# A change to a kernel

A Trainium2 kernel in raw Bass. Each change is traced through the code before it is run; then its result is given, and at the end why.

## The inputs

The reference program's inputs, by name, type and shape:

~~~text
x: float32 [16, 64, 256]
ctx_768: float32 [16, 1024, 192]
L0_xattn_Wq: float32 [256, 256]
L0_xattn_bq: float32 [256]
L0_xattn_Wk: float32 [256, 192]
L0_xattn_bk: float32 [256]
L0_xattn_Wv: float32 [256, 192]
L0_xattn_bv: float32 [256]
L0_attn_w_qkv: float32 [256, 768]
L0_attn_ln_w: float32 [256]
L0_attn_w_proj: float32 [256, 256]
L0_ffn_gate_w: float32 [8, 256]
L0_ffn_w1: float32 [8, 256, 704]
L0_ffn_w2: float32 [8, 704, 256]
L0_ffn_w3: float32 [8, 256, 704]
L0_ffn_sw1: float32 [256, 384]
L0_ffn_sw2: float32 [384, 256]
L0_ffn_sw3: float32 [256, 384]
L1_xattn_Wq: float32 [256, 256]
L1_xattn_bq: float32 [256]
L1_xattn_Wkv: float32 [512, 192]
L1_xattn_bkv: float32 [512]
L1_xattn_Wo: float32 [256, 256]
L1_xattn_bo: float32 [256]
L1_attn_attention_mask: int32 [4, 512]
L1_attn_ln_attn_g: float32 [256]
L1_attn_ln_attn_b: float32 [256]
L1_attn_Wq: float32 [256, 256]
L1_attn_bq: float32 [256]
L1_attn_Wk: float32 [256, 256]
L1_attn_bk: float32 [256]
L1_attn_Wv: float32 [256, 256]
L1_attn_bv: float32 [256]
L1_attn_ln_conv_g: float32 [256]
L1_attn_ln_conv_b: float32 [256]
L1_attn_conv_w: float32 [256, 64, 4]
L1_attn_conv_b: float32 [256]
L1_attn_ln_boom_g: float32 [256]
L1_attn_ln_boom_b: float32 [256]
L1_attn_Wb: float32 [1024, 256]
L1_attn_bb: float32 [1024]
L1_attn_Wu: float32 [256, 1024]
L1_attn_bu: float32 [256]
L1_ffn_router_W: float32 [256, 8]
L1_ffn_router_b: float32 [8]
L1_ffn_W1: float32 [8, 256, 1024]
L1_ffn_b1: float32 [8, 1024]
L1_ffn_W2: float32 [8, 1024, 256]
L1_ffn_b2: float32 [8, 256]
L2_xattn_Wq: float32 [256, 512]
L2_xattn_Wk: float32 [192, 512]
L2_xattn_Wv: float32 [192, 512]
L2_xattn_Wo: float32 [512, 256]
L2_xattn_bo: float32 [256]
L2_attn_theta_log: float32 [128]
L2_attn_nu_log: float32 [128]
L2_attn_gamma_log: float32 [128]
L2_attn_B_re: float32 [128, 256]
L2_attn_B_im: float32 [128, 256]
L2_attn_C_re: float32 [256, 128]
L2_attn_C_im: float32 [256, 128]
L2_attn_D: float32 [256]
L2_ffn_Wg: float32 [256, 8]
L2_ffn_bg: float32 [8]
L2_ffn_W1: float32 [8, 256, 1024]
L2_ffn_W2: float32 [8, 256, 1024]
L2_ffn_W3: float32 [8, 1024, 256]
L3_xattn_Wq: float32 [256, 512]
L3_xattn_Wk: float32 [192, 512]
L3_xattn_Wv: float32 [192, 512]
L3_xattn_Wo: float32 [512, 256]
L3_xattn_bo: float32 [256]
L3_attn_in_proj_w: float32 [256, 1024]
L3_attn_conv_w: float32 [512, 1, 3]
L3_attn_conv_b: float32 [512]
L3_attn_x_proj_w: float32 [512, 544]
L3_attn_dt_proj_w: float32 [512, 512]
L3_attn_dt_proj_b: float32 [512]
L3_attn_out_proj_w: float32 [512, 256]
L3_attn_A_log: float32 [512, 16]
L3_attn_D_param: float32 [512]
L3_ffn_k0: bool [512, 1024]
L3_ffn_k1: bool [1024, 1024]
L3_ffn_k2: bool [1024, 256]
L3_ffn_s0: float32 []
L3_ffn_s1: float32 []
L3_ffn_s2: float32 []
~~~

## The kernel

This version passes the check below. Parts that the changes do not touch are left out, as marked.

~~~python
import concourse.bass as bass
from concourse import mybir
from contextlib import ExitStack
F32 = mybir.dt.float32
F32R = mybir.dt.float32r
U8 = mybir.dt.uint8
I32 = mybir.dt.int32
ALU = mybir.AluOpType
ACT = mybir.ActivationFunctionType
AX = mybir.AxisListType
P = 128
B, S, D = 16, 64, 256
# ... lines 13 to 15 left out
SK, CC = 1024, 192
C1 = CC - P
KT = SK // P
HALF = 512
HT = NT // 2
# ... lines 21 to 23 left out
class Chip:
    SEMS = 36
    def __init__(self, nc):
# ... lines 27 to 46 left out
        self.keys_in = [nc.alloc_semaphore(f"keys_in_{n}") for n in range(4)]
        self.context_in = [nc.alloc_semaphore(f"context_in_{n}") for n in range(4)]
# ... lines 49 to 63 left out
class Stage:
    def __init__(self, chip):
        self.chip, self.nc = chip, chip.nc
# ... lines 67 to 76 left out
    def sbuf(self, *shape, dtype=F32):
        self.chip.names = n = self.chip.names + 1
        return self.stack.enter_context(self.nc.sbuf_tensor(f"buf{n}", list(shape), dtype))
    def psum(self, *shape):
        self.chip.names = n = self.chip.names + 1
        return self.stack.enter_context(self.nc.psum_tensor(f"acc{n}", list(shape), F32))
    def sems(self, n):
        return [self.mine.pop() for _ in range(n)]
# ... lines 85 to 94 left out
    def __init__(self, eng, sem, base=0):
        self.eng, self.sem, self.base, self.n = eng, sem, base, 0
# ... lines 97 to 101 left out
    def __init__(self, chip, st, src, twice=False, ahead=False):
        self.src, self.twice, self.n, self.ahead = src, twice, chip.norm, ahead
# ... lines 104 to 142 left out
        self.chip, self.statistics, self.keep, self.tiles = chip, statistics, keep, tiles
        self.links = 0
        self.rooted, self.inverted, self.normed, self.turned = st.sems(4)
        chip.normed_tiles = tiles
# ... lines 147 to 185 left out
class FirstHalf:
    def __init__(self, chip, st, statistics, keep, dst, banks):
        self.chip, self.statistics, self.keep, self.dst, self.banks = chip, statistics, keep, dst, banks
        self.scaled, self.by_act, self.by_dve, self.turned = st.sems(4)
        chip.normed_tiles = HT
# ... lines 191 to 197 left out
    def on_vector(self, dve, measure):
        n, src = self.chip.norm, self.statistics.src
# ... lines 200 to 208 left out
    def on_scalar(self, act):
        n, src = self.chip.norm, self.statistics.src
# ... lines 211 to 234 left out
        self.chip, self.landed = chip, landed
    def one_tile(self, dve, c, X, j):
        chip, n = self.chip, self.chip.norm
# ... lines 238 to 269 left out
        self.loads = [(self.x_part[:, :, :], w["L3_attn_x_proj_wT"]), (self.dt[:, :, :], w["L3_attn_dt_proj_w"])]
        self.filled, self.copied, self.kept = chip.step_filled, chip.step_copied, chip.step_kept
# ... lines 272 to 289 left out
    for _ in range(n):
# ... lines 291 to 307 left out
def normed_jobs(chip, src, keep, dst, ident, jobs, loads=(), gain=None, twice=False, sets=(), setup=None, early=None,
                at=None, then=None, nbanks=4, also=None, stats=None, own=None, each_half=None, rest_at=None, ahead=None, both=False):
    nc = chip.nc
    n = chip.norm
    first, chip.normed_tiles = chip.normed_tiles, 0
    late, chip.late = chip.late, None
# ... lines 314 to 346 left out
        for _, _, _, on, _ in jobs:
# ... lines 348 to 492 left out
def matmul_jobs(chip, jobs, loads, setup=None, nbanks=6, then=None, stats=None, twice=False, ahead=(), also=None, first=None,
                between=None):
    nc = chip.nc
    with Stage(chip) as st:
# ... lines 497 to 501 left out
        for _, _, on, _ in jobs:
# ... lines 503 to 533 left out
        def _(act):
            for dst, src in loads[1::2]:
                act.dma_start(dst, src).then_inc(loaded, 16)
            if loads:
                act.wait_ge(loaded, 16 * len(loads))
# ... lines 539 to 549 left out
        def _(dve):
            if loads:
                dve.wait_ge(loaded, 16 * len(loads))
# ... lines 553 to 576 left out
def copy_out(dst):
    def write(eng, acc):
        return eng.copy(dst, acc) if is_scalar_engine(eng) else eng.tensor_copy(dst, acc)
    return write
def is_scalar_engine(eng):
    return eng.engine == mybir.EngineType.Activation
def halves(h):
    return slice(h * HALF, (h + 1) * HALF)
# ... lines 585 to 589 left out
        self.chip = chip
# ... lines 591 to 594 left out
        self.loads = [(self.par[:, n:n + 1], w["L2_attn_" + x]) for n, x in enumerate(("theta_log", "nu_log", "gamma_log"))
                      ] + [(self.restart[:, :], w["L2_attn_restart"].partition_broadcast(P))]
# ... lines 597 to 599 left out
        chip, par = self.chip, self.par
# ... lines 601 to 611 left out
        for part in (6.28125, 0.0019350051879882812, 3.0199e-07):
# ... lines 613 to 645 left out
def lru(chip, X, xn, xnT, ident, w, front, ahead):
# ... lines 647 to 649 left out
    with ExitStack() as es:
# ... lines 651 to 655 left out
        part, drive = [sb(P, HALF) for _ in range(4)], [sb(P, HALF) for _ in range(2)]
# ... lines 657 to 661 left out
        def recurrence(st, turned, banks, features, act_steps, statistics, next_norm):
            driven, steps, turned_back, read_out, added = st.sems(5)
            out = [turned[n % 2][n // 2] for n in range(4)]
            def on_pe(pe):
# ... lines 666 to 675 left out
                for j in range(NT):
                    if j % 4 == 0:
                        pe.wait_ge(turned_back, j // 4 + 1)
                    if j >= 4:
                        pe.wait_ge(added, j - 3)
# ... lines 681 to 686 left out
                pe.wait_ge(added, 5)
            def on_dve(dve):
# ... lines 689 to 714 left out
                for j in range(NT):
                    dve.wait_ge(read_out, j + 1)
                    dve.tensor_tensor(X[:, j, :], X[:, j, :], out[j % 4][:, 0:D], ALU.add).then_inc(added, 1)
                    dve.wait_ge(added, j + 1)
# ... lines 719 to 725 left out
        normed_jobs(chip, X, xn, xnT, ident, [],
                    loads=[(Cre[:, :], w["C_re"]), (Cim[:, :], w["C_im"]), (Dd[:, :, :], w["D"])],
# ... lines 728 to 744 left out
        chip.names = n = chip.names + 1
# ... lines 746 to 752 left out
def binary_mlp(chip, X, xn, xnT, ident, w, front, ahead):
# ... lines 754 to 756 left out
    with ExitStack() as es:
# ... lines 758 to 767 left out
        def mlp(st, turned, banks, features, act_steps, statistics, next_norm):
            (scaled, x_split, filled, evicted, rounded, split_by_dve, split_by_pool, bits_by_act, bits_by_dve,
             finished, stored) = st.sems(11)
# ... lines 771 to 879 left out
        normed_jobs(chip, X, xn, x_upper, ident, [],
                    loads=[(sc[:, n:n + 1], w[f"s{n}"].partition_broadcast(P)) for n in range(3)],
# ... lines 882 to 886 left out
def conv_pool_mlp(chip, X, xn, xnT, ident, w, front, ahead):
# ... lines 888 to 891 left out
    with ExitStack() as es:
# ... lines 893 to 898 left out
        with ExitStack() as inner:
# ... lines 900 to 906 left out
            def convolved(st, turned, banks, features, act_steps, statistics, next_norm):
                biased, filled, summed = st.sems(3)
# ... lines 909 to 932 left out
            normed_jobs(chip, X, H, lambda c, h: hp[:, c, h * 8:h * 8 + 8, PAD:], ident, [],
                        loads=[(W[:, n, :, :], w["W" + x]) for n, x in enumerate("qkv")] +
# ... lines 935 to 938 left out
        def pooled(st, turned, banks, features, act_steps, statistics, next_norm):
# ... lines 940 to 943 left out
            projected, evicted, queries_pooled, keyed, keys_pooled, valued, added = st.sems(7)
# ... lines 945 to 981 left out
            def on_dve(dve):
# ... lines 983 to 1000 left out
                def by_values(j):
# ... lines 1002 to 1004 left out
                    if j >= 2:
                        dve.wait_ge(added, j - 1)
# ... lines 1007 to 1009 left out
                    dve.tensor_tensor(H[:, j, :], H[:, j, :], t_sb[j % 2][:, :], ALU.add).then_inc(added, 1)
                    dve.wait_ge(added, j + 1)
# ... lines 1012 to 1027 left out
        normed_jobs(chip, H, xn, aT, ident, [], gain=gains[:, 1], stats=H, ahead=xn, own=pooled,
                    then={"act": lambda act, done: work["act"](act)})
# ... lines 1030 to 1039 left out
        normed_jobs(chip, H, xn, aT, ident, jobs, gain=gains[:, 2], rest_at=2, own=add_bias)
# ... lines 1041 to 1049 left out
        matmul_jobs(chip, jobs, [], stats=X, ahead=ahead)
E = 8
def peeled(eng, n, first=1, last=0):
# ... lines 1053 to 1059 left out
def gate_products(chip, X, xn, xnT, ident, gate, gate_bias, logits, loads):
    jobs = []
    for j in range(NT):
        def write(eng, acc, j=j):
# ... lines 1064 to 1067 left out
    normed_jobs(chip, X, xn, xnT, ident, jobs, loads=loads, both=True, then={"dve": lambda dve, done: chip.wait_far(dve)})
class Choice:
# ... lines 1070 to 1074 left out
        self.hit, self.rest, self.ex, self.place = (sb(P, NT, E) for _ in range(4))
        self.part, self.top, self.best = sb(P, K, NT, E), sb(P, NT), sb(P, NT)
    def choose(self, c, dve, descending):
        wide = [P, NT, E]
        for k in range(self.K):
            left = self.logits[:, :, :]
            if k:
                c.link(dve.scalar_tensor_tensor(out=self.rest[:, :, :], in0=self.picks[:, 0, :, :], scalar=-3.0e38,
                                                in1=left, op0=ALU.mult, op1=ALU.add))
                left = self.rest[:, :, :]
# ... lines 1085 to 1110 left out
    def rows(self, c, dve, row):
        wide = [P, self.K, NT, E]
        c.link(dve.tensor_tensor(self.part[:, :, :, :], self.picks[:, :, :, :],
                                 self.place[:, :, :].unsqueeze(1).broadcast_to(wide), ALU.mult))
        c.link(dve.tensor_reduce(row[:, :, :].rearrange("p k j -> p (k j)"),
                                 self.part[:, :, :, :].rearrange("p k j e -> p (k j) e"), AX.X, ALU.add))
    def shift(self, dve):
        return dve.tensor_tensor(self.rest[:, :, :], self.logits[:, :, :],
                                 self.top[:, :].unsqueeze(2).broadcast_to([P, NT, E]), ALU.subtract)
    def exponent(self, act):
        return act.activation(self.ex[:, :, :], self.rest[:, :, :], ACT.Exp)
    def weigh(self, c, dve, scale, over_all):
        K = self.K
        wide = [P, K, NT, E]
        c.link(dve.tensor_tensor(self.part[:, :, :, :], self.picks[:, :, :, :],
                                 self.ex[:, :, :].unsqueeze(1).broadcast_to(wide), ALU.mult))
        c.link(dve.tensor_reduce(scale[:, :, :].rearrange("p k j -> p (k j)"),
                                 self.part[:, :, :, :].rearrange("p k j e -> p (k j) e"), AX.X, ALU.add))
# ... lines 1129 to 1142 left out
def routed_experts(chip, X, xn, xnT, ident, logits, K, tables, width, gated, loads_of, ahead, shared=None, step=None):
# ... lines 1144 to 1149 left out
    RING = 4
    with ExitStack() as es:
# ... lines 1152 to 1184 left out
        with Stage(chip) as st:
# ... lines 1186 to 1201 left out
            up_in, down_in, row_in, written = st.sems(2), st.sems(2), st.sems(2), st.sems(2)
            steps, ranked, numbered, placed, tabled, shifted, exp_done = st.sems(7)
# ... lines 1204 to 1207 left out
            (padded, turned, taken_ready, up_filled, silu_done, hid_ready, down_filled, given_ready,
             rest_filled, rest_done, first_added, added, earlier_written, all_written) = st.sems(14)
# ... lines 1210 to 1233 left out
            def _(sync):
# ... lines 1235 to 1241 left out
                def weights(n, i, x):
# ... lines 1243 to 1245 left out
                    for dst, src in to_up:
                        sync.dma_start(dst, src).then_inc(up_in[x], 16)
                    if bias:
                        wait_past(sync, hid_ready, (n - 1) * M)
                        for dst, src in to_bias:
                            sync.dma_start(dst, src).then_inc(chip.up_bias_in[x], 16)
                    wait_past(sync, given_ready if bias else down_filled, n - 1)
                    for dst, src in to_down:
                        sync.dma_start(dst, src).then_inc(down_in[x], 16)
# ... lines 1255 to 1279 left out
                if step:
                    sync.wait_ge(step.kept, 4 * 16)
# ... lines 1282 to 1302 left out
            def _(pe):
# ... lines 1304 to 1381 left out
                pe.wait_ge(added, 2)
# ... lines 1383 to 1437 left out
            def _(dve):
# ... lines 1439 to 1502 left out
                def measure(j):
                    dve.wait_ge(*landed(j))
                    dve.scalar_tensor_tensor(out=X[:, j, :], in0=back[:, j, :], scalar=scale[:, 0, j:j + 1],
                                             in1=X[:, j, :], op0=ALU.mult, op1=ALU.add).then_inc(added, 1)
                    dve.wait_ge(added, j + 1)
# ... lines 1508 to 1548 left out
        routed_experts(chip, X, xn, xnT, ident, logits, 1, tables, 1024, False, loads_of, ahead, step=chip.step_parts)
# ... lines 1550 to 1555 left out
        self.chip, self.w = chip, w
# ... lines 1557 to 1563 left out
def capacity_experts(chip, X, xn, xnT, ident, w, front, ahead):
# ... lines 1565 to 1571 left out
    RING = 4
    with ExitStack() as es:
# ... lines 1574 to 1601 left out
        with Stage(chip) as st:
# ... lines 1603 to 1615 left out
            up_in, down_in, row_in, written, written_early = (st.sems(2) for _ in range(5))
            scattered, gathered = chip.slots_scattered, chip.slots_gathered
            (turned, taken_ready, up_filled, silu_done, hid_ready, down_filled, out_ready, turned_back, given_ready,
             added, steps, ranked, numbered, placed, found, shifted, exp_done) = st.sems(17)
# ... lines 1620 to 1674 left out
            def _(pe):
# ... lines 1676 to 1740 left out
                pe.wait_ge(added, NT + 2)
# ... lines 1742 to 1776 left out
            def _(dve):
# ... lines 1778 to 1783 left out
                def add_early():
                    for j in range(NT):
                        if j % 4 == 0:
                            dve.wait_ge(chip.slots_gathered_early[j // 4], 64)
                        dve.scalar_tensor_tensor(out=X[:, j, :], in0=back_early[:, j, :], scalar=scale[:, 1, j:j + 1],
                                                 in1=X[:, j, :], op0=ALU.mult, op1=ALU.add).then_inc(added, 1)
                def measure(j):
                    dve.wait_ge(*landed(j))
                    dve.wait_ge(added, NT + j)
                    dve.scalar_tensor_tensor(out=X[:, j, :], in0=back[:, j, :], scalar=scale[:, 0, j:j + 1],
                                             in1=X[:, j, :], op0=ALU.mult, op1=ALU.add).then_inc(added, 1)
                    dve.wait_ge(added, NT + j + 1)
# ... lines 1796 to 1826 left out
                        dve.wait_ge(silu_done, n + 1)
                        dve.tensor_tensor(hid[:, m, :], sil[:, n % RING, :], acc_up[n % RING][:, 1, 0:CAP], ALU.mult
                                          ).then_inc(hid_ready, 1)
                        if e and m == 2:
                            give_out(e - 1)
                give_out(E - 1)
                add_early()
                next_norm.on_vector(dve, measure)
def one_head_xattn_front(chip, w):
    Wq, bq = front_views(chip, (DC, D), (DC,))
    return (Wq, bq), [(Wq[:, :, :], w["Wq"]), (bq, w["bq"])]
# ... lines 1838 to 1843 stand in the diff
        ct0, ct1 = [[sb(P, SK) for _ in range(2)] for _ in range(RING)], [[sb(P, HALF) for _ in range(2)] for _ in range(RING)]
        q0, q1, of_bias = sb(P, T), sb(P, T), sb(P, PAIRS)
        weights = QueryWeights(chip, sb, front)
        out0, out1 = sb(P, D), sb(C1 + 1, D)
        def load_keys(sync, p):
            for x in range(2):
                b, r = 2 * p + x, p % RING
                sync.dma_start(ct0[r][x][:, :], w["ctxT"][b, 0:P]).then_inc(chip.keys_in[r], 16)
                for h in range(2):
                    sync.dma_start(ct1[r][x][h * C1:h * C1 + C1, :], w["ctxT"][b, P:CC, halves(h)]
                                   ).then_inc(chip.keys_in[r], 16)
        def load_context(sync, p):
            for x in range(2):
                sync.dma_start(ctx[p % RING][x][:, :, :], w["ctx"][2 * p + x]).then_inc(chip.context_in[p % RING], 16)
        def load_first(sync):
            chip.load_far(sync, [(out0[:, :], w["Wv"][0:P]), (out1[0:C1, :], w["Wv"][P:CC]), (out1[C1:C1 + 1, :], w["bv"])])
        def load_pairs(*pairs):
            def load(sync):
                for p in pairs:
                    load_keys(sync, p)
# ... lines 1864 to 1883 left out
                        then={"dve": lambda dve, done: chip.wait_far(dve)})
        with Stage(chip) as st:
            probs = [st.sbuf(P, SK) for _ in range(2)]
            probsT = [st.sbuf(P, KT, P) for _ in range(2)]
            mixed = st.sbuf(P, CC)
            m0, m1 = st.sbuf(P, P), st.sbuf(C1 + 1, P)
            negmax, shift, total, inverse = (st.sbuf(P, PAIRS) for _ in range(4))
            acc_s = [st.psum(P, SK) for _ in range(2)]
            acc_t = st.psum(P, KT, P)
            acc_m = st.psum(P, HALF)
# ... lines 1894 to 1900 stand in the diff
            block = st.block()
            @block.sync
            def _(sync):
# ... lines 1904 to 1920 stand in the diff
                        for x in range(2):
                            b, to = 2 * p + x, slice(x * S, x * S + S)
                            pe.matmul(s[to, halves(h)], q0[:, b * S:b * S + S], ct0[r][x][:, halves(h)],
                                      start=True, stop=False)
                    for h in range(2):
                        for x in range(2):
                            b, to, at = 2 * p + x, slice(x * S, x * S + S), slice(h * C1, h * C1 + C1)
                            ins = pe.matmul(s[to, halves(h)], q1[at, b * S:b * S + S], ct1[r][x][at, :],
                                            start=False, stop=True)
                    ins.then_inc(scored, 1)
                def turn_mixed(p):
                    pe.wait_ge(mixed_ready, p + 1)
                    pe.transpose(acc_m0, mixed[:, 0:P], ident[:, :])
                    pe.transpose(acc_m1, mixed[:, P:CC], ident[:, :]).then_inc(mixed_turned, 1)
                def turn(p):
                    pe.wait_ge(exp_done, p + 1)
                    if p:
                        pe.wait_ge(turned_copied, p)
                    for k in range(KT):
                        ins = pe.transpose(acc_t[:, k, :], probs[p % 2][:, tile(k)], ident[:, :])
                    ins.then_inc(turned, 1)
                def output(p):
                    pe.wait_ge(mixed_copied, p + 1)
                    if p == 0:
                        pe.wait_ge(ones_ready, 1)
                    if p:
                        pe.wait_ge(added, p)
                    pe.matmul(acc_y[:, 0:D], m0[:, :], out0[:, :], start=True, stop=False)
                    pe.matmul(acc_y[:, 0:D], m1[:, :], out1[:, :], start=False, stop=True).then_inc(y_filled, 1)
                def mix(p):
                    r = p % RING
                    pe.wait_ge(chip.context_in[r], 32 * (p // RING) + 32)
                    pe.wait_ge(turned_copied, p + 1)
                    if p:
                        pe.wait_ge(mixed_copied, p)
                    for k in range(KT):
                        for x in range(2):
                            to = slice(x * S, x * S + S)
                            ins = pe.matmul(acc_o[to, :], probsT[p % 2][:, k, to], ctx[r][x][:, k, :],
# ... lines 1960 to 1965 left out
                        pe.wait_ge(exp_done, PAIRS - 1)
                        next_norm.turn(pe, lambda c, j: first_features[:, c, tile(j)])
                    if i >= 3:
                        turn_mixed(i - 3)
                    if 1 <= i <= PAIRS:
                        turn(i - 1)
                    if i >= 3:
                        output(i - 3)
                    if 2 <= i <= PAIRS + 1:
                        mix(i - 2)
                idle_products(chip, pe, acc_s[1], 4)
# ... lines 1977 to 1982 stand in the diff
            def _(act):
                chip.phases.sines(act)
                def exponent(p):
                    act.wait_ge(shift_ready, p + 1)
                    if p >= 2:
                        act.wait_ge(turned, p - 1)
                    act.activation(probs[p % 2][:, :], acc_s[p % 2][:, :], ACT.Exp, bias=shift[:, p:p + 1],
                                   accum_out=total[:, p:p + 1]).then_inc(exp_done, 1)
                def keep_mixed(p):
                    act.wait_ge(mixed_turned, p + 1)
                    if p:
                        act.wait_ge(y_filled, p)
                    act.copy(m0[:, :], acc_m0)
                    act.copy(m1[0:C1, :], acc_m1).then_inc(mixed_copied, 1)
# ... lines 1997 to 2002 stand in the diff
                next_norm.wait_normed(act)
                statistics.root(act)
            @block.vector
            def _(dve):
                def largest(p):
                    v = slice(p, p + 1)
                    dve.wait_ge(scored, p + 1)
                    dve.tensor_reduce(negmax[:, v], acc_s[p % 2][:, :], AX.X, ALU.max, negate=True).then_inc(max_ready, 1)
                    dve.wait_ge(max_ready, p + 1)
                    dve.scalar_tensor_tensor(out=shift[:, v], in0=negmax[:, v], scalar=of_bias[:, v], in1=of_bias[:, v],
                                             op0=ALU.subtract, op1=ALU.add).then_inc(shift_ready, 1)
                def keep(p):
# ... lines 2015 to 2017 left out
                    dve.tensor_copy(probsT[p % 2][:, :, :], acc_t[:, :, :]).then_inc(turned_copied, 1)
                def scale(p):
                    v = slice(p, p + 1)
                    dve.reciprocal(inverse[:, v], total[:, v]).then_inc(inverse_ready, 1)
                    dve.wait_ge(inverse_ready, p + 1)
                    dve.wait_ge(mixed_filled, p + 1)
                    if p:
                        dve.wait_ge(mixed_turned, p)
                    dve.tensor_scalar(mixed[:, :], acc_o, inverse[:, v], None, ALU.mult).then_inc(mixed_ready, 1)
                def add(p):
                    dve.wait_ge(y_filled, p + 1)
                    dve.tensor_tensor(X[:, p, :], X[:, p, :], acc_y[:, 0:D], ALU.add).then_inc(added, 1)
                    dve.wait_ge(added, p + 1)
# ... lines 2031 to 2036 stand in the diff
                        keep(i - 1)
                    if i >= 3:
                        add(i - 3)
                    if 2 <= i <= PAIRS + 1:
                        dve.wait_ge(exp_done, i - 1)
                        scale(i - 2)
                statistics.close(dve)
class QueryWeights:
    def __init__(self, chip, sb, front):
        self.chip = chip
# ... lines 2047 to 2050 left out
    def loads(self, w):
# ... lines 2052 to 2079 left out
def load_tokens(chip, X, ident, w, load_first, load_later, weights):
    with Stage(chip) as st:
        spread, filled, phases_in = st.sems(3)
        acc_whole, acc_rest = st.psum(P, DC, 2 * P), st.psum(P, HALF)
        acc_row, acc_bias = acc_rest[:, 0:D], acc_rest[:, D:D + DC + 1]
        zeroed, eps_set, ident_in = st.sems(3)
        x_in = st.sems(4)
# ... lines 2087 to 2102 left out
        def _(act):
            for to, source in chip.phases.loads:
                act.dma_start(to, source).then_inc(phases_in, 16)
            act.wait_ge(phases_in, 16 * len(chip.phases.loads))
# ... lines 2107 to 2119 left out
        def _(sync):
# ... lines 2121 to 2124 left out
            for to, source in chip.first_loads + weights.loads(w):
# ... lines 2126 to 2131 left out
def attend_eight(chip, X, xn, xnT, q0, q1, Wv0, Wv1, Wo, bias, first, w, ident, ahead):
# ... lines 2133 to 2137 left out
    with Stage(chip) as st:
        ct0, ct1, ctx = [first[0], st.sbuf(P, SK)], [first[1], st.sbuf(P, HALF)], [first[2], st.sbuf(P, KT, CC)]
# ... lines 2140 to 2151 left out
        keys_in, ctx_in = st.sems(2), st.sems(2)
        (scored, part_most, most_ready, most_turned, top_ready, top_spread, spread_copied, shifted, exp_done, adding,
         partial_ready, summed, inverse_ready, mixed, mixed_copied, values_filled, values_ready, y_filled, added,
         biased, ones_ready) = st.sems(21)
# ... lines 2156 to 2162 left out
        def _(sync):
            st.clear_other_set(sync)
            chip.load_far(sync, ahead)
            for b in range(1, B):
                x = b % 2
                if b >= 2:
                    sync.wait_ge(scored, 4 * b - 4)
                sync.dma_start(ct0[x][:, :], w["ctxT"][b, 0:P]).then_inc(keys_in[x], 16)
                for h in range(2):
                    sync.dma_start(ct1[x][h * C1:h * C1 + C1, :], w["ctxT"][b, P:CC, halves(h)]
                                   ).then_inc(keys_in[x], 16)
                if b >= 2:
                    sync.wait_ge(mixed, 2 * b - 2)
                sync.dma_start(ctx[x][:, :, :], w["ctx"][b]).then_inc(ctx_in[x], 16)
# ... lines 2177 to 2200 left out
        def _(pe):
            def scores(p):
# ... lines 2203 to 2205 left out
                elif y == 0:
                    pe.wait_ge(keys_in[x], 48 * ((b - 1) // 2) + 48)
                for n in range(KT):
                    if p and n % 4 == 0:
                        pe.wait_ge(shifted, 2 * p - 1 + n // 4)
                    pe.matmul(acc_s[:, n, :], ct0[x][:, tile(key_tile(n))], q0[:, b, 4 * y:4 * y + 4, :],
                              start=(n % 2 == 0), stop=False)
                for n in range(2):
                    for i in range(2):
                        for h in range(2):
                            at, k = slice(h * C1, h * C1 + C1), 2 * n + i
                            ins = pe.matmul(acc_s[:, 4 * n + 2 * h + i, :], ct1[x][at, tile(k)],
                                            q1[at, b, 4 * y:4 * y + 4, :], start=False, stop=(i == 1))
                    ins.then_inc(scored, 1)
# ... lines 2220 to 2231 left out
            def mix_wide(p, following):
# ... lines 2233 to 2237 left out
                if p:
                    pe.wait_ge(mixed_copied, p)
                for n in range(KT):
# ... lines 2241 to 2246 left out
                    pe.matmul(acc_m[:, 0:ROWS], ctx[x][:, key_tile(n), 0:P], probsT[y][:, n, :], start=(n == 0),
                              stop=(n == KT - 1))
            def mix_rest(p):
                x, y = p // 2 % 2, p % 2
                for n in range(KT):
                    for s in range(2):
                        ins = pe.matmul(acc_m[s * C1:s * C1 + C1, 2 * P:3 * P], ctx[x][:, key_tile(n), P:CC],
# ... lines 2254 to 2268 left out
            def project_values(g):
                pe.wait_ge(mixed_copied, 4 * g + 4)
                if g:
                    pe.wait_ge(added, g)
                for i in range(HEADS // 2):
                    for s in range(2):
                        pe.matmul(acc_v[s * C1:s * C1 + C1, i, :], Wv0[:, i, s * C1:s * C1 + C1],
# ... lines 2276 to 2280 left out
            def project_out(g):
# ... lines 2282 to 2284 left out
                ins.then_inc(y_filled, 1)
# ... lines 2286 to 2311 left out
        def _(act):
# ... lines 2313 to 2321 left out
            def keep(p):
# ... lines 2323 to 2328 left out
                act.copy(m1[g % 2][:, 2 * e:2 * e + 2, at:at + S],
                         acc_m[:, 2 * P:3 * P].rearrange("p (h s) -> p h s", s=S)).then_inc(mixed_copied, 1)
# ... lines 2331 to 2344 left out
        def _(dve):
            def find_most(p):
                for n in range(2):
                    dve.wait_ge(scored, 2 * p + n + 1)
# ... lines 2349 to 2371 left out
            def add(g):
                if g == 0:
                    dve.wait_ge(biased, 1)
                dve.wait_ge(y_filled, g + 1)
                dve.tensor_tensor(X[:, g, :], X[:, g, :], acc_y, ALU.add).then_inc(added, 1)
                dve.wait_ge(added, g + 1)
# ... lines 2378 to 2394 left out
def eight_head_xattn(chip, X, xn, xnT, ident, w, Wq, ahead):
# ... lines 2396 to 2398 left out
    with ExitStack() as es:
# ... lines 2400 to 2402 left out
        ct0, ct1, ctx = sb(P, SK), sb(P, HALF), sb(P, KT, CC)
        def first_batch(sync):
            sync.dma_start(ct0[:, :], w["ctxT"][0, 0:P]).then_inc(chip.first_keys_in, 16)
            for h in range(2):
                sync.dma_start(ct1[h * C1:h * C1 + C1, :], w["ctxT"][0, P:CC, halves(h)]).then_inc(chip.first_keys_in, 16)
            sync.dma_start(ctx[:, :, :], w["ctx"][0]).then_inc(chip.first_context_in, 16)
            chip.first_keys += 3
            chip.first_contexts += 1
        with ExitStack() as inner:
# ... lines 2412 to 2423 left out
            normed_jobs(chip, X, xn, xnT, ident, jobs,
                        loads=[(WkT[:, :, :], w["WkT"]), (Wv0[:, :, :], w["Wv0"]), (Wv1[:, :, :], w["Wv1"]),
# ... lines 2426 to 2428 left out
            for i in range(MC):
                for t, qd in enumerate((q0, q1)):
                    for h in range(2):
                        for e in range(2):
                            at = slice(e * DH, e * DH + DH)
                            def write(eng, acc, qd=qd, n=2 * i + e, h=h):
                                dst = qd[:, 8 * h:8 * h + 8, n, :]
                                src = acc.rearrange("p (b s) -> p b s", s=S)
                                return eng.copy(dst, src) if is_scalar_engine(eng) else eng.tensor_copy(dst, src)
# ... lines 2438 to 2440 left out
        attend_eight(chip, X, xn, xnT, q0, q1, Wv0, Wv1, Wo, bias, (ct0, ct1, ctx), w, ident, ahead)
# ... lines 2442 to 2444 left out
def sixteen_head_xattn(chip, X, xn, xnT, ident, w, front, ahead):
# ... lines 2446 to 2450 left out
    UNITS = 4
    HT = KT // 2
    with ExitStack() as es:
# ... lines 2454 to 2460 left out
        def first_batch(sync):
            sync.dma_start(first_ct0[:, :], w["ctxT"][0, 0:P]).then_inc(chip.first_keys_in, 16)
            for g in range(2):
                sync.dma_start(first_ct1[g * C1:g * C1 + C1, :], w["ctxT"][0, P:CC]).then_inc(chip.first_keys_in, 16)
# ... lines 2465 to 2469 left out
        for h in range(2):
            for m in range(DC):
                def write(eng, acc, m=m, h=h):
                    src = acc.rearrange("p (b s) -> p b s", s=S)
                    for t in range(2):
                        dst = a[:, 8 * h:8 * h + 8, m, t, :]
                        if is_scalar_engine(eng):
                            ins = eng.activation(dst, src, ACT.Identity, bias=shift[:, m, t:t + 1], scale=side[:, t:t + 1])
                        else:
                            ins = eng.tensor_scalar(dst, src, bq[:, m:m + 1], side[:, t:t + 1], ALU.add, ALU.mult)
# ... lines 2480 to 2482 left out
        normed_jobs(chip, X, xn, xnT, ident, jobs,
                    loads=[(Wk0[:, :], w["Wk"][0:P]), (Wkv1[0:C1, :], w["Wk"][P:CC]),
                           (Wv0[:, :], w["Wv"][0:P]), (Wkv1[C1:P, :], w["Wv"][P:CC]), (Wo[:, :, :], w["Wo"]),
# ... lines 2486 to 2488 left out
        with Stage(chip) as st:
            ct0, ct1 = [first_ct0, st.sbuf(P, SK)], [first_ct1, st.sbuf(P, SK)]
# ... lines 2491 to 2495 left out
            low, gap, factor, part = st.sbuf(P, UNITS), st.sbuf(P, 2, UNITS), st.sbuf(P, 2, UNITS), st.sbuf(P, 2, UNITS)
# ... lines 2497 to 2500 left out
            acc_t = [st.psum(P, HT, P) for _ in range(2)]
# ... lines 2502 to 2504 left out
            ctx_in = st.sems(2)
            (scored, max_ready, exp_done, turned, copied_by_dve, copied_by_act, mixed, low_ready, gap_ready, factor_ready,
             part_ready, whole_ready, inverse_ready, weight_ready, spread_ready, spread_turned, scale_ready, scaled_ready,
             both_ready, mixed_ready, y_filled, added, kv_filled, kv_ready, biased) = st.sems(25)
            statistics = Statistics(chip, st, X, twice=True)
            block = st.block()
            first_banks = [acc_k[:, :], acc_t[0].rearrange("p k r -> p (k r)"), acc_t[1].rearrange("p k r -> p (k r)"),
# ... lines 2512 to 2517 left out
            def _(sync):
                st.clear_other_set(sync)
                chip.load_far(sync, ahead)
                for b in range(1, B):
# ... lines 2522 to 2524 left out
                    sync.dma_start(ct0[x][:, :], w["ctxT"][b, 0:P]).then_inc(ctx_in[x], 16)
                    for g in range(2):
                        sync.dma_start(ct1[x][g * C1:g * C1 + C1, :], w["ctxT"][b, P:CC]).then_inc(ctx_in[x], 16)
                chip.wait_far(sync)
            @block.gpsimd
            def _(pool):
# ... lines 2531 to 2534 left out
                for q in range(QUADS):
# ... lines 2536 to 2539 left out
                    pool.tensor_tensor(part[:, :, :], factor[:, :, :], total[:, x, :, :], ALU.mult).then_inc(part_ready, 1)
                    pool.wait_ge(part_ready, q + 1)
                    pool.tensor_tensor(whole[:, :], part[:, 0, :], part[:, 1, :], ALU.add).then_inc(whole_ready, 1)
# ... lines 2543 to 2553 left out
            def _(pe):
# ... lines 2555 to 2562 left out
                def project(n):
# ... lines 2564 to 2571 left out
                    pe.matmul(keys, Wkv1[0:C1, tile(j // 2)], ct1[x][0:C1, halves(j % 2)], start=True, stop=False)
                    for t in range(2):
                        pe.matmul(values[:, t * D:(t + 1) * D], ct1[x][C1:P, tile(2 * j + t)], Wkv1[C1:P, :],
                                  start=(t == 0), stop=False)
                    for t in range(2):
                        ins = pe.matmul(values[:, t * D:(t + 1) * D], ct0[x][:, tile(2 * j + t)], Wv0[:, :],
                                        start=False, stop=(t == 1))
                    ins.then_inc(kv_filled, 1)
                    pe.matmul(keys, Wk0[:, tile(j // 2)], ct0[x][:, halves(j % 2)], start=False, stop=True
                              ).then_inc(kv_filled, 1)
                def scores(s):
# ... lines 2583 to 2589 left out
                    for i in range(UNITS):
                        at = slice(32 * i, 32 * i + 32)
                        pe.matmul(acc_s[i][:, :], a[at, b, c, :, :], kT[b % 2][at, c, halves(h)], start=True, stop=True
                                  ).then_inc(scored, 1)
                def turn(s, i):
# ... lines 2595 to 2601 left out
                    for k in range(HT):
                        ins = pe.transpose(acc_t[i % 2][:, k, :], probs[s % 2][:, i, tile(k)], ident[:, :])
                    ins.then_inc(turned, 1)
                def mix(s):
# ... lines 2606 to 2611 left out
                    if s >= 9 and s % 8 == 1:
                        pe.wait_ge(added, s // 8)
# ... lines 2614 to 2627 left out
                def output(g):
                    pe.wait_ge(mixed_ready, 4 * g + 4)
                    for c in range(DC):
                        ins = pe.matmul(acc_y, mT[g % 2][:, c, :], Wo[:, c, :], start=(c == 0), stop=(c == DC - 1))
                    ins.then_inc(y_filled, 1)
# ... lines 2633 to 2653 left out
            def _(act):
                def project_out(n):
                    b, j = n // 2 // PER_BATCH, n // 2 % PER_BATCH
                    act.wait_ge(kv_filled, n + 1)
                    if n % 2:
                        if j == 0 and b >= 2:
                            act.wait_ge(scored, UNITS * PER_BATCH * (b - 1))
# ... lines 2661 to 2679 left out
                def keep_last(s):
# ... lines 2681 to 2683 left out
                    act.copy(probsT[:, s % 2, 3, :, :], acc_t[1][:, :, :]).then_inc(copied_by_act, 1)
# ... lines 2685 to 2699 left out
            def _(dve):
                def largest(s, i):
                    dve.wait_ge(scored, UNITS * s + i + 1)
# ... lines 2703 to 2710 left out
                def keep(s, i):
# ... lines 2712 to 2714 left out
                    dve.tensor_copy(probsT[:, s % 2, i, :, :], acc_t[i % 2][:, :, :]).then_inc(copied_by_dve, 1)
# ... lines 2716 to 2718 left out
                def finish(q):
# ... lines 2720 to 2728 left out
                    if g >= 2 and q % 4 == 0:
                        dve.wait_ge(y_filled, g - 1)
                    dve.scalar_tensor_tensor(out=mT[g % 2][:, c, at:at + S], in0=both[:, 0:S], scalar=bv[:, c:c + 1],
                                             in1=both[:, S:2 * S], op0=ALU.add, op1=ALU.add).then_inc(mixed_ready, 1)
                def add(g):
                    if g == 0:
                        dve.wait_ge(biased, 1)
                    dve.wait_ge(y_filled, g + 1)
                    dve.tensor_tensor(X[:, g, :], X[:, g, :], acc_y, ALU.add).then_inc(added, 1)
                    dve.wait_ge(added, g + 1)
# ... lines 2739 to 2760 left out
def selective_scan(chip, X, xn, xnT, ident, w, front, ahead):
# ... lines 2762 to 2764 left out
    with ExitStack() as es:
# ... lines 2766 to 2776 left out
        with ExitStack() as inner:
# ... lines 2778 to 2806 left out
            normed_jobs(chip, X, xn, xnT, ident, jobs,
                        loads=[(A[:, :, :], w["A_log"]), (Dp[:, :], w["D_param"]), (dtb[:, :], w["dt_proj_b"]),
# ... lines 2809 to 2812 left out
        with ExitStack() as inner:
# ... lines 2814 to 2817 left out
            with Stage(chip) as st:
# ... lines 2819 to 2822 left out
                (projected, rows_kept, filled, magnitude, exp_done, links, raised, log_done, du_ready, turned, copied,
                 last_copied, rows_turned, rows_ready, rates_ready, kept) = st.sems(16)
# ... lines 2825 to 2831 left out
                def _(sync):
                    st.clear_other_set(sync)
                    sync.wait_ge(rows_kept, 2)
                    sync.dma_start(rows_dram, bc[NS:2 * NS, :]).then_inc(kept, 16)
                    sync.wait_ge(kept, 16)
# ... lines 2837 to 2924 left out
                def _(dve):
                    chain = Chain(dve, links)
                    def part(q):
# ... lines 2928 to 2956 left out
        ROUNDS, UNITS = C // 2 * NS, C * NS
        with Stage(chip) as st:
# ... lines 2959 to 2962 left out
            rows_in = st.sems(2)
            (diag_ready, exp_done, driven, scanned, read_by_pool, read_by_dve, paired, summed, kept, gated) = st.sems(10)
# ... lines 2965 to 2978 left out
            def _(pe):
# ... lines 2980 to 2989 left out
                def add_up(n):
                    q, y = n // 4, n % 2
                    if n % (2 * NS) < 2 and n >= 2 * NS:
                        pe.wait_ge(kept, y + 1)
# ... lines 2994 to 3030 left out
            def _(dve):
# ... lines 3032 to 3048 left out
                def keep(c, sums):
                    dve.wait_ge(summed, sums)
                    dve.scalar_tensor_tensor(out=u[:, c, :], in0=u[:, c, :], scalar=Dp[:, c:c + 1], in1=acc_y[c % 2][:, :],
                                             op0=ALU.mult, op1=ALU.add).then_inc(kept, 1)
# ... lines 3053 to 3060 left out
                dve.wait_ge(kept, C)
# ... lines 3062 to 3064 left out
            def _(pool):
                def gates(c):
                    pool.wait_ge(kept, c + 1)
# ... lines 3068 to 3094 left out
        matmul_jobs(chip, jobs, [], stats=X, ahead=ahead,
                    between={1 + n: first_signs(n % DC, n // DC) for n in range(4)})
# ... lines 3097 to 3099 left out
def local_attention(chip, X, xn, xnT, ident, w, W, ahead):
# ... lines 3101 to 3103 left out
    with ExitStack() as es:
# ... lines 3105 to 3109 left out
        with ExitStack() as inner:
# ... lines 3111 to 3161 left out
            normed_jobs(chip, X, xn, xnT, ident, jobs,
                        loads=[(Wp[:, :, :], w["w_proj"]), (mask[:, :], w["side"]), (lnw[:, :], w["ln_w"]),
# ... lines 3164 to 3169 left out
            with Stage(chip) as st:
# ... lines 3171 to 3173 left out
                units = [(0, 0, 0), (0, 1, 0), (1, 0, 0), (1, 1, 0), (1, 0, 1), (1, 1, 1)]
# ... lines 3175 to 3210 left out
        with Stage(chip) as st:
# ... lines 3212 to 3216 left out
            acc_t = st.psum(P, 4, P)
# ... lines 3218 to 3220 left out
            (scored, max_ready, shifted, exp_done, summed, inverted, normed, turned, turned_copied, mixed, mixed_copied,
             y_filled, added, late_kept) = st.sems(14)
# ... lines 3223 to 3243 left out
            def _(pe):
                def scores(g):
# ... lines 3246 to 3262 left out
                    ins.then_inc(scored, 1)
                def turn(g, x):
                    pe.wait_ge(normed, g + 1)
                    if g or x:
                        pe.wait_ge(turned_copied, 2 * g + x)
# ... lines 3268 to 3272 left out
                def mix(g):
                    pe.wait_ge(turned_copied, 2 * g + 2)
                    if g:
                        pe.wait_ge(mixed_copied, g)
# ... lines 3277 to 3290 left out
                def output(g):
                    pe.wait_ge(mixed_copied, g + 1)
                    if g:
                        pe.wait_ge(added, g)
                    for i in range(4):
                        ins = pe.matmul(acc_y[:, 0:D], mT[g % 2][:, i, :], Wp[:, i, :], start=(i == 0), stop=(i == 3))
                    ins.then_inc(y_filled, 1)
# ... lines 3298 to 3310 left out
            def _(act):
# ... lines 3312 to 3314 left out
                def keep(g, x):
# ... lines 3316 to 3318 left out
                    act.copy(probsT[g % 2][:, x, :, :], acc_t[:, :, :]).then_inc(turned_copied, 1)
                def keep_mixed(g):
                    act.wait_ge(mixed, g + 1)
                    if g >= 2:
                        act.wait_ge(y_filled, g - 1)
# ... lines 3324 to 3326 left out
                    ins.then_inc(mixed_copied, 1)
# ... lines 3328 to 3344 left out
            def _(dve):
                def shift(g):
                    t, m = blocks(probs[g % 3]), largest[g % 2]
                    s = acc_s[g % 2].rearrange("p y i s -> p (y i) s")
                    dve.wait_ge(scored, g + 1)
# ... lines 3350 to 3376 left out
def program(nc, w, out, stages):
    chip = Chip(nc)
    with ExitStack() as es:
# ... lines 3380 to 3382 left out
        ident = es.enter_context(nc.sbuf_tensor("identity", [P, P], F32))
        zeros = chip.zeros = es.enter_context(nc.sbuf_tensor("zeros", [P, D], F32))
        chip.sent_rows = nc.dram_tensor("rows_sent", [TILES * P, D], F32, kind="Internal").ap()
        chip.done_rows = nc.dram_tensor("rows_done", [TILES * P, D], F32, kind="Internal").ap()
        slots = E * int(T / E * 1.25)
        chip.slots_sent = nc.dram_tensor("slots_sent", [slots + E * T, D], F32, kind="Internal").ap()
        chip.slots_done = nc.dram_tensor("slots_done", [slots + 1, D], F32, kind="Internal").ap()
        chip.slots_early = nc.dram_tensor("slots_early", [slots - slots // E + 1, D], F32, kind="Internal").ap()
        chip.sent, chip.done = (r.rearrange("(n p) d -> n p d", p=P) for r in (chip.sent_rows, chip.done_rows))
        chip.norm = Norm(buffers(chip, es))
        chip.late_rows = es.enter_context(nc.sbuf_tensor("late_rows", [P, HT, D], F32))
        chip.row_int = es.enter_context(nc.sbuf_tensor("row_int", [P, 2, NT], I32))
        chip.late_scale = es.enter_context(nc.sbuf_tensor("late_scale", [P, HT], F32))
        chip.phases = Phases(chip, buffers(chip, es), w)
        chip.front = es.enter_context(nc.sbuf_tensor("first_weights", [P, FRONT], F32))
# ... lines 3398 to 3401 left out
        chip.first_loads = fronts[0][1]
        chip.ident = ident
        chip.out = out
        chip.step_weights = nc.dram_tensor("step_weights", [P, 4, HALF], F32, kind="Internal").ap()
# ... lines 3406 to 3424 left out
def layouts(inputs):
# ... lines 3426 to 3470 left out
    for p in ("L2_xattn_", "L3_xattn_"):
# ... lines 3472 to 3477 left out
        rest = np.zeros((2, C1, 4, 2, 64), np.float32)
# ... lines 3479 to 3561 left out
~~~

## The check

Each version is built for the chip and then run in the instruction-level simulator with its race detector on. The run must end, and the outputs must be finite and agree with the reference within bounds. A version can fail by a data race, a semaphore race, a deadlock, NaN or inf, wrong values, a read of memory that it has not written, or a refusal by the build. The simulator fills memory that was never written with NaN and refuses most reads of bytes that still belong to an earlier tile.

## Change 1, to the kernel above

~~~diff
--- before.py
+++ after.py
@@ -1838,6 +1838,7 @@
 def one_head_xattn(chip, X, xn, xnT, ident, w, front, ahead):
     nc = chip.nc
     PAIRS, RING = NT, 4
+    TURNED, PARTS = 4, 6
     with ExitStack() as es:
         sb = buffers(chip, es)
         ctx = [[sb(P, KT, CC) for _ in range(2)] for _ in range(RING)]
@@ -1894,7 +1895,7 @@
             acc_o, acc_m0, acc_m1 = acc_m[:, 0:CC], acc_m[:, D:D + P], acc_m[0:C1, D + P:D + 2 * P]
             acc_y = st.psum(P, HALF)
             (ones_ready, scored, max_ready, shift_ready, exp_done, turned, turned_copied, mixed_filled, inverse_ready,
-             mixed_ready, mixed_turned, mixed_copied, y_filled, added) = st.sems(14)
+             mixed_ready, mixed_turned, mixed_copied, y_filled, added, keys_turned, keys_by_act, keys_by_dve, rest_ready) = st.sems(18)
             statistics = Statistics(chip, st, X, ahead=True)
             next_norm = Ahead(chip, st, statistics, xn, 6)
             first_features = acc_s[0].rearrange("p (c t) -> p c t", c=DC)
@@ -1904,17 +1905,49 @@
                 st.clear_other_set(sync)
                 load_pairs(3)(sync)
                 for p in range(RING, PAIRS):
-                    sync.wait_ge(scored, p - RING + 1)
-                    load_keys(sync, p)
+                    if p != TURNED:
+                        sync.wait_ge(scored, p - RING + 1)
+                        load_keys(sync, p)
                     sync.wait_ge(mixed_filled, p - RING + 1)
                     load_context(sync, p)
                 chip.load_far(sync, ahead)
                 chip.wait_far(sync)
+            rest = [st.sbuf(P, 4, 2 * C1) for _ in range(2)]
+            def keys_part(u):
+                r, x, part = TURNED % RING, u // 3, u % 3
+                return ct1[r][x][:, :] if part == 2 else ct0[r][x][:, halves(part)]
+            def turned_part(u):
+                return acc_t[:, 4 * (u % 2):4 * (u % 2) + 4, :]
+            def keep_keys(eng, units, kept):
+                for u in units:
+                    eng.wait_ge(keys_turned, u + 1)
+                    copy_out(keys_part(u).rearrange("p (k s) -> p k s", s=P))(eng, turned_part(u)).then_inc(kept, 1)
             @block.tensor
             def _(pe):
+                def turn_keys():
+                    r = TURNED % RING
+                    pe.wait_ge(chip.context_in[r], 32 * (TURNED // RING) + 32)
+                    pe.wait_ge(turned_copied, TURNED - 1)
+                    pe.wait_ge(scored, TURNED - RING + 1)
+                    for u in range(PARTS):
+                        x, part = u // 3, u % 3
+                        if u >= 2:
+                            pe.wait_ge((keys_by_act, keys_by_dve)[u % 2], u // 2)
+                        if part == 2:
+                            pe.wait_ge(rest_ready, x + 1)
+                        for q in range(4):
+                            src = rest[x][:, q, :] if part == 2 else ctx[r][x][:, 4 * part + q, 0:P]
+                            ins = pe.transpose(turned_part(u)[:, q, :], src, ident[:, :])
+                        ins.then_inc(keys_turned, 1)
+                    pe.wait_ge(keys_by_act, PARTS // 2)
+                    pe.wait_ge(keys_by_dve, PARTS // 2)
                 def scores(p):
                     r, s = p % RING, acc_s[p % 2]
-                    pe.wait_ge(chip.keys_in[r], 96 * (p // RING) + 96)
+                    if p == TURNED:
+                        turn_keys()
+                    else:
+                        loads = p // RING - (r == TURNED % RING and p > TURNED)
+                        pe.wait_ge(chip.keys_in[r], 96 * loads + 96)
                     if p >= 2:
                         pe.wait_ge(exp_done, p - 1)
                     for h in range(2):
@@ -1977,6 +2010,10 @@
             @block.gpsimd
             def _(pool):
                 chip.phases.table(pool)
+                pool.wait_ge(chip.context_in[TURNED % RING], 32 * (TURNED // RING) + 32)
+                for x in range(2):
+                    pool.tensor_copy(rest[x][:, :, :].rearrange("p k (h c) -> p h k c", h=2),
+                                     ctx[TURNED % RING][x][:, :, P:CC].rearrange("p (h k) c -> p h k c", h=2)).then_inc(rest_ready, 1)
                 next_norm.normalise(pool, range(0, HT))
                 next_norm.normalise(pool, range(HT, next_norm.tiles))
             @block.scalar
@@ -1997,6 +2034,8 @@
                 for i in range(PAIRS + 3):
                     if i >= 3:
                         keep_mixed(i - 3)
+                    if i == TURNED:
+                        keep_keys(act, range(0, PARTS, 2), keys_by_act)
                     if i < PAIRS:
                         exponent(i)
                 next_norm.copy(act, lambda c: first_features[:, c, :], xnT)
@@ -2031,6 +2070,8 @@
                     statistics.tile(dve, p)
                 dve.memset(m1[C1:C1 + 1, :], 1.0).then_inc(ones_ready, 1)
                 for i in range(PAIRS + 3):
+                    if i == TURNED:
+                        keep_keys(dve, range(1, PARTS, 2), keys_by_dve)
                     if i < PAIRS:
                         largest(i)
                     if 1 <= i <= PAIRS:
~~~

### Trace

1. The hunks in order.
 - Constants: TURNED=4 and PARTS=6.
 - Semaphores: `st.sems(14)` becomes `st.sems(18)`, adding keys_turned, keys_by_act, keys_by_dve and rest_ready.
 - Sync loop: the key DMA of pair 4 is dropped, along with its `scored` wait.
 - New buffers: rest, two of [128,4,128] fp32. New views: keys_part over ct0/ct1[0], and turned_part over the two halves of acc_t.
 - PE: `turn_keys()` runs inside `scores(4)` in place of the keys_in wait.
 - Pool: two copies from ctx[0][x] into rest.
 - Act: `keep_keys` for units 0, 2, 4 at i=4, after `keep_mixed`.
 - DVE: `keep_keys` for units 1, 3, 5 at i=4, before `largest`.

2. Semaphores and space. SEMS is 36. Another stage draws 10+17=27 named ones plus helpers, so 18 plus helpers is plausible; the allocator lines are left out. The rest buffers add 2 × 4·128·4 = 4096 bytes per partition. The total cannot be formed from the printed lines.

3. Sync loop. r=4%4=0. For p=4 only `wait_ge(mixed_filled, 1)` and `load_context(sync, 4)` remain. The dropped `scored >= 1` wait protected ct0[0]/ct1[0] against overwriting. Is that protection still there? `turn_keys` has `pe.wait_ge(scored, TURNED - RING + 1)` = 1 before its transposes, and the evictions wait on keys_turned, so it moved. For p=5 the keys wait scored>=2 and load ring slot 1, as before. keys_in[0] ends at 96, and only p=0 waits on it (p=8 does not exist), so the expression with `loads` gives 1 for p=5, 6, 7, hence 192, which two loads of 96 supply.

4. Do the values land in the right layout? In `mix`, ctx[:, k, :] pairs with probsT k, made from probs columns tile(k), so ctx[p,k,c] is key 128k+p. Transposing ctx[:, 4·part+q, 0:P] gives channel rows and keys 512·part+128q+p, which is ct0 columns halves(part). For part 2, rest[p,q,64h+c]=ctx[p,4h+q,128+c]; its transpose has row 64h+c and column 128q+p, which is key 512h+128q+p. That is what `load_keys` put into ct1[h*C1:...]. The contents match.

5. PSUM banks. acc_t is 8·128·4 = 4096 bytes, two banks; turned_part(0) is one 2 KiB bank and turned_part(1) the other. Act reads only even units, DVE only odd ones, so a collision between them would need one bank and they use two. PE rewrites unit u's bank after `(keys_by_act, keys_by_dve)[u % 2] >= u // 2`: u=2 needs act>=1, u=3 dve>=1, u=4 act>=2, u=5 dve>=2. The Trainium skill's rule on PSUM is to guard by bank and quadrant, and these waits do so. Before unit 0, `turned_copied >= 3` means keep(0..2) are done; keep(2) sits at DVE i=3. The two final waits of 3 protect acc_t for turn(3).

6. Pool. `context_in[0] >= 64` is both loads of slot 0; no later load touches slot 0. The operands are SBUF fp32 on both sides, with shapes [128,2,4,64]. rest_ready reaches 1 and 2, and PE waits x+1 before units 2 and 5. `chip.phases.table(pool)` stands earlier, its body left out.

7. Can PE reach `turn_keys`? Its context wait of 64 needs mix(0), from `if 2 <= i`, at i=2. That precedes scores(4) in PE order. This wait is met.

8. Where does scores(4) stand against `turn_mixed`? The call of `scores` is not printed; lines 1960 to 1965 are left out. However, from `if i >= 3: turn_mixed(i - 3)` on, the loop body is printed whole: turn_mixed, turn, output, mix, then `idle_products`. No `scores` is there. So it must be called ahead of turn_mixed in the body, as the `if i < PAIRS` loops on the other engines suggest. PE i=3 is scores(3), turn_mixed(0), turn(2), output(0), mix(1). PE i=4 is scores(4) with turn_keys, and only then turn_mixed(1).

9. Act at i=4. The printed order is:
 - `if i >= 3: keep_mixed(i - 3)`, that is keep_mixed(1);
 - `if i == TURNED: keep_keys(act, range(0, PARTS, 2), keys_by_act)`;
 - exponent(4).
 keep_mixed(1) opens with `act.wait_ge(mixed_turned, p + 1)` = 2. mixed_turned gains one per `turn_mixed`: 1 after turn_mixed(0), and 2 only after turn_mixed(1).

10. Run it. PE at i=4 issues units 0 and 1, raising keys_turned to 2. DVE, past scale(1), copies unit 1 and raises keys_by_dve to 1. Unit 2 on PE waits `keys_by_act >= 1`. Act has not reached keep_keys: it waits mixed_turned>=2. That increment is on turn_mixed(1), behind unit 2 in PE's stream. PE waits for act and act waits for PE.

11. Could something break the ring? Only `turn_mixed` increments mixed_turned in the printed code, and only `keep_keys` on act increments keys_by_act. Each waiting instruction sits on its own engine's stream, so neither engine passes its wait. If scores ran one pair ahead, at PE i=3, act at its i=3 would finish keep_mixed(0) only after turn_mixed(0), again behind turn_keys, so an earlier placement is no better.

12. DVE ends up stuck as well: unit 3 needs keys_turned>=4, with keys_turned at 2. Its place before `largest(4)` is otherwise harmless, since its i=3 work (keep(2), add(0), scale(1)) needs only PE i=3.

13. Weighing. Layout, banks and the reuse of slot 0 hold. The cycle between `keep_mixed(1)` ahead of `keep_keys` on act, and `turn_keys` ahead of `turn_mixed(1)` on PE, arises on every schedule. No certain earlier fault appears in the printed lines; the space total and the helpers' semaphores remain open. The run is expected to stop with PE waiting for keys_by_act at 1 and act waiting for mixed_turned at 2.

Verdict before the run: it deadlocks (chance of passing: 3 in 100).

### Result

The version deadlocked.

~~~text
DeadlockException: Deadlock detected!
simulate(): machine quiescent with 19 timeline(s) still parked — deadlock:
  core 0 I-348: parked on SemWait { wait: SyncWait { sync_type: semaphore, id: 128, ant_name: Some("stage_0_28"), wait_mode: sem_ge_imm, wait_value: Some(3), wait_reg: None }, receive_overhead_ns: 0 }
  core 0 I-487: parked on SemWait { wait: SyncWait { sync_type: semaphore, id: 120, ant_name: Some("stage_0_20"), wait_mode: sem_ge_imm, wait_value: Some(1), wait_reg: None }, receive_overhead_ns: 12 }
  core 0 I-866: parked on SemWait { wait: SyncWait { sync_type: semaphore, id: 117, ant_name: Some("stage_0_17"), wait_mode: sem_ge_imm, wait_value: Some(8), wait_reg: None }, receive_overhead_ns: 35 }
[cut]
~~~

## Trying a fix

Steps 9 and 10 found it. `stage_0_20` at 1 is likely PE's `keys_by_act` wait for unit 2, by pop order; `stage_0_28` at 3 is then sync's `mixed_filled` wait for pair 6, a follower. Act must copy keys before `keep_mixed(1)`. The message is cut.

~~~diff
--- before.py
+++ after.py
@@ -2033,8 +2033,8 @@
                     act.copy(m1[0:C1, :], acc_m1).then_inc(mixed_copied, 1)
                 for i in range(PAIRS + 3):
+                    if i == TURNED:
+                        keep_keys(act, range(0, PARTS, 2), keys_by_act)
                     if i >= 3:
                         keep_mixed(i - 3)
-                    if i == TURNED:
-                        keep_keys(act, range(0, PARTS, 2), keys_by_act)
                     if i < PAIRS:
                         exponent(i)
~~~

Act now reaches `keep_keys` after `exponent(3)`, which needs nothing behind `turn_keys`. All six units can drain, PE runs on to `turn_mixed(1)`, and `keep_mixed(1)` follows. No count or buffer changes, and DVE's copies already stand clear of the ring. The remaining risk is a hidden fault in the Pool copies, the rebuilt layout or left-out helpers; the printed indices and bank guards agree, so a pass is likely. Chance of passing: 88 in 100.

The patched version passed the check.

The run confirms that act's order alone blocked the change: with the two calls swapped, all pairs finish and the outputs agree with the reference. The patched version was not run on a chip. The patch cures the fault and gives up no part of the change; `keep_mixed(1)` merely follows act's three key copies. DVE needs no such move. The tie of `stage_0_20` and `stage_0_28` to names rests on left-out allocator lines.

## Why change 1 failed

The deciding rule comes from the code's waits: an increment must not stand behind a wait that depends on it. Before the change, `scores(4)` waited for a DMA count on `chip.keys_in` and for `exp_done` at 3, neither of which needs `keep_mixed(1)`. A chip would hang too, because the Trainium skill's "TensorE: Matmul & The Clock Gate" page gives ScalarE a strict FIFO queue and completes matmuls in program order.

The trace in hindsight. The trace's forecast was right. Steps 9 and 10 decided it, and they hold.

Step 8 inferred the place of `scores`, whose call is in left-out lines. The parked wait for 3 on `stage_0_28`, likely `mixed_filled`, supports it: had `scores(4)` stood one iteration earlier, `mix(1)` would be behind it and sync would likely be parked on 2. Steps 2 and 6 left the space total, the helpers' semaphores and the body of `chip.phases.table` open. The patched version passes with the same buffers, the same `st.sems(18)` and the same Pool code, so the build and simulator accept them. The trace named no second fault, and the run showed none.

To carry over. When a transfer in which the producer waits for the consumer, as for a buffer to be free again, is inserted into interleaved loops, compare its place on both streams with the existing handshakes around it. If the producer must finish the transfer before it raises a semaphore to some count, the consumer must not wait for that count before serving the transfer.
